# A change to a kernel

A Trainium2 kernel in Tile for eight cores. Each change is traced through the code before it is run; then its result is given, and at the end why.

## The inputs

From the reference program:

~~~python
kernel_name = 'mk_prb_d1_jaxref_r4_a3a1dd'
~~~

The reference program's inputs, by name, type and shape, before any split over the cores:

~~~text
L0_attn_x: bfloat16 [2, 2048, 256]
L0_attn_Wqk_t: bfloat16 [256, 256]
L0_attn_Wv_t: bfloat16 [256, 256]
L0_attn_Wo_t: bfloat16 [256, 256]
L0_attn_tau_t: bfloat16 [16, 1, 1]
L0_attn_Wqk_c: bfloat16 [256, 256]
L0_attn_Wv_c: bfloat16 [256, 256]
L0_attn_Wo_c: bfloat16 [256, 256]
L0_attn_tau_c: bfloat16 [8, 1, 1]
L0_attn_ln1_w: bfloat16 [256]
L0_attn_ln1_b: bfloat16 [256]
L0_attn_ln2_w: bfloat16 [256]
L0_attn_ln2_b: bfloat16 [256]
L0_attn_gamma1: bfloat16 [256]
L0_attn_gamma2: bfloat16 [256]
L0_ffn_router_W: bfloat16 [256, 8]
L0_ffn_router_b: bfloat16 [8]
L0_ffn_W1: bfloat16 [8, 256, 1024]
L0_ffn_b1: bfloat16 [8, 1024]
L0_ffn_W2: bfloat16 [8, 1024, 256]
L0_ffn_b2: bfloat16 [8, 256]
~~~

## The kernel

This version passes the check below.

~~~python
import concourse.bass as bass
import concourse.tile as tile
from concourse import mybir
from concourse.libnrt import logical_to_physical_core_id
from concourse.masks import make_identity
from concourse.kernels.custom_comms.operand import get_peer_info
dt = mybir.dt
BF, F32 = dt.bfloat16, dt.float32
A = mybir.AluOpType
AF = mybir.ActivationFunctionType
AX = mybir.AxisListType
EPS = 1e-5
ALL = [list(range(8))]
def input_shard_spec():
    head4 = ("core_b", "hbm")
    return {
        "L0_attn_x": ("core_a", None, None),
        "L0_attn_Wqk_t": (None, head4),
        "L0_attn_Wv_t": (None, head4),
        "L0_attn_tau_t": (head4, None, None),
    }
def kernel(tc, ins, outs):
    nc = tc.nc
    V, S, G, PE, SY = nc.vector, nc.scalar, nc.gpsimd, nc.tensor, nc.sync
    out = outs[0]
    x = ins["L0_attn_x"]
    from contextlib import ExitStack
    es = ExitStack()
    with es:
        cst = es.enter_context(tc.sbuf_pool(name="cst", bufs=1))
        wk = es.enter_context(tc.sbuf_pool(name="wk", bufs=2))
        ep = es.enter_context(tc.sbuf_pool(name="ep", bufs=7))
        wpl = es.enter_context(tc.sbuf_pool(name="wpl", bufs=6))
        dr = es.enter_context(tc.tile_pool(name="dram", bufs=1, space=bass.MemoryType.DRAM))
        sp_ = es.enter_context(tc.psum_pool(name="sps", bufs=3))
        op_ = es.enter_context(tc.psum_pool(name="ops", bufs=1))
        mp_ = es.enter_context(tc.psum_pool(name="mps", bufs=1))
        def chip(arm):
            rank = arm.logical % 8
            return rank, [type(arm.pa).from_phys(logical_to_physical_core_id(arm.logical - rank + r, arm.node_id_4),
                                                 node_id=arm.node_id_4) for r in range(8)]
        def ct(shape, dtype, name):
            return cst.tile(shape, dtype, name=name)
        wide = [True]
        def misc():
            if wide[0]:
                return sp_.tile([128, 1024], F32, name="sm", tag="s")[:, 0:512]
            return mp_.tile([128, 512], F32, name="misc", tag="misc")[:]
        def miscb():
            if wide[0]:
                return sp_.tile([128, 2048], BF, name="smb", tag="s")[:, 0:1024]
            return mp_.tile([128, 1024], BF, name="miscb", tag="misc")[:]
        es.enter_context(tc.manual_schedule(engines={mybir.EngineType.PE, mybir.EngineType.Activation}))
        S.preload_act_table_set("natural_log_exp_and_others")
        idf = ct([128, 128], F32, "idf")
        with tc.high_priority(offset=600):
            make_identity(nc, idf[:])
        idb = ct([128, 128], BF, "idb")
        with tc.high_priority(offset=600):
            G.tensor_copy(idb[:], idf[:])
        epst = ct([128, 1], F32, "epst")
        eps2 = ct([128, 1], F32, "eps2")
        with tc.high_priority(offset=600):
            G.memset(epst[:], EPS)
            G.memset(eps2[:], EPS * EPS + EPS)
        warm = ct([128, 512], BF, "warm")
        V.memset(warm[:], 0.0)
        snd = [ct([128, 1024], BF, f"snd{i}") for i in range(2)]
        snT = [ct([128, 16, 32], BF, f"snT{i}") for i in range(2)]
        pbat = PE.partition_id() // 4
        vp = V.partition_id() // 4
        vbat, vb4 = vp * 4, vp * 512
        xt = [ct([128, 4, 256], BF, f"xt{P}") for P in range(4)]
        xv = x.rearrange("b (P p q) d -> (b P) p q d", P=4, q=4)
        for q in (0, 2):
            SY.dma_start(out=xt[0][:, q:q + 2], in_=xv[0][:, q:q + 2])
        for P in range(1, 4):
            SY.dma_start(out=xt[P][:], in_=xv[P])
        tau4 = ct([128, 4], BF, "tau4")
        S.dma_start(out=tau4[:], in_=ins["L0_attn_tau_t"].rearrange("h a b -> (a b) h").broadcast_to([128, 4]))
        vec = [ct([4, 128], BF, f"vec{i}") for i in range(2)]
        for i, n in enumerate(("ln1_w", "ln1_b")):
            S.dma_start(out=vec[0][2 * i:2 * i + 2], in_=ins["L0_attn_" + n].rearrange("(k p) -> k p", p=128))
        wq = ct([128, 2, 64], BF, "wq")
        S.dma_start(out=wq[:], in_=ins["L0_attn_Wqk_t"].rearrange("(k p) c -> p k c", p=128))
        wv = ct([128, 2, 64], BF, "wv")
        S.dma_start(out=wv[:], in_=ins["L0_attn_Wv_t"].rearrange("(k p) c -> p k c", p=128))
        pid = SY.partition_id()
        xo = ct([128, 4, 256], BF, "xo")
        SY.dma_start(out=xo[:], in_=x.rearrange("b (P p q) d -> (b q) p P d", P=4, q=4)[bass.ds(pid % 4, 1)][0])
        for i, n in enumerate(("ln2_w", "ln2_b")):
            SY.dma_start(out=vec[1][2 * i:2 * i + 2], in_=ins["L0_attn_" + n].rearrange("(k p) -> k p", p=128))
        rw = ct([128, 2, 8], BF, "rw")
        SY.dma_start(out=rw[:], in_=ins["L0_ffn_router_W"].rearrange("(k p) c -> p k c", p=128))
        rb = ct([128, 8], BF, "rb")
        SY.dma_start(out=rb[:], in_=ins["L0_ffn_router_b"].rearrange("(o c) -> o c", o=1).broadcast_to([128, 8]))
        b1r = ct([64, 128], BF, "b1r")
        SY.dma_start(out=b1r[:], in_=ins["L0_ffn_b1"].rearrange("e (f p) -> (e f) p", p=128))
        b2 = ct([8, 256], BF, "b2")
        SY.dma_start(out=b2[:], in_=ins["L0_ffn_b2"][:, :])
        wqc = ct([128, 2, 256], BF, "wqc")
        SY.dma_start(out=wqc[:], in_=ins["L0_attn_Wqk_c"].rearrange("(k p) c -> p k c", p=128))
        wvc = ct([128, 2, 256], BF, "wvc")
        SY.dma_start(out=wvc[:], in_=ins["L0_attn_Wv_c"].rearrange("(k p) c -> p k c", p=128))
        woc = ct([128, 2, 256], BF, "woc")
        SY.dma_start(out=woc[:], in_=ins["L0_attn_Wo_c"].rearrange("(k p) c -> p k c", p=128))
        gam1 = ct([128, 256], BF, "gam1")
        SY.dma_start(out=gam1[:], in_=ins["L0_attn_gamma1"].rearrange("(o c) -> o c", o=1).broadcast_to([128, 256]))
        gam2 = ct([128, 256], BF, "gam2")
        SY.dma_start(out=gam2[:], in_=ins["L0_attn_gamma2"].rearrange("(o c) -> o c", o=1).broadcast_to([128, 256]))
        tauc = ct([128, 2], BF, "tauc")
        tcv = ins["L0_attn_tau_c"].rearrange("(v k) a b -> k (a b) v", k=4)
        for k in range(4):
            SY.dma_start(out=tauc[32 * k:32 * k + 32], in_=tcv[k].broadcast_to([32, 2]), allow_slow_non_contiguous=True)
        wo = ct([128, 4, 256], BF, "wo")
        G.memset(wo[:], 0.0)
        wov = ins["L0_attn_Wo_t"].rearrange("(R h d) c -> h d R c", h=4, d=16)
        for h in range(4):
            SY.dma_start(out=wo[32 * h:32 * h + 16], in_=wov[h])
        def busy(n):
            if not wt:
                wt.append(mp_.tile([128, 512], F32, name="misc", tag="misc"))
            for _ in range(n):
                PE.matmul(wt[0][:], lhsT=warm[:, 0:128], rhs=warm[:], start=True, stop=True)
        wt = []
        wps = misc()
        for _ in range(14):
            PE.matmul(wps, lhsT=warm[:, 0:128], rhs=warm[:], start=True, stop=True)
        def rsq(out_ap, in_ap, bias, scale=1.0):
            t = wk.tile([128, 4], F32, name="rsqt")
            n = in_ap.shape[1]
            S.activation(t[:, 0:n], in_ap, AF.Ln, bias=bias, scale=scale)
            S.activation(out_ap, t[:, 0:n], AF.Exp, scale=-0.5)
        behind = []
        def seq(op):
            with ExitStack() as order:
                if behind:
                    order.enter_context(tc.issue_after(behind[-1]))
                behind.append(op().ins)
        def moments(mv, xx, st=None, qs=range(4)):
            st = st or wk.tile([128, 4, 6], F32, name="st")
            for q in qs:
                V.bn_stats(st[:, q, :], xx[:, q, :])
            V.bn_aggr(mv[:, qs[0], :], st[:, qs[0], :])
            for q in qs[1:]:
                V.bn_aggr(mv[:, q, :], st[:, q, :])
        lnv = ct([128, 8], F32, "lnv")
        def vectors(i):
            pv = miscb()
            PE.transpose(pv[:, 0:4], vec[i][:], idb[0:4, 0:4])
            (V.tensor_copy if i else S.copy)(lnv[:, 4 * i:4 * i + 4], pv[:, 0:4])
        def lnc(i, k):
            return lnv[:, 2 * i + k:2 * i + k + 1]
        lb1 = ct([128, 2, 128], BF, "lb1")
        lb2 = ct([128, 2, 128], BF, "lb2")
        vb = ct([128, 64], F32, "vb")
        def vbias():
            pb = misc()
            for k in range(2):
                PE.matmul(pb[:, 0:64], lhsT=lb1[:, k, :], rhs=wv[:, k, :], start=(k == 0), stop=(k == 1))
            V.tensor_copy(vb[:], pb[:, 0:64])
        LT, RT, VA, LR = [], [], [], []
        for P in range(4):
            if P == 0:
                LR.append(None)
                LT.append(ct([128, 512], BF, "LT0"))
                RT.append(ct([128, 512], BF, "RT0"))
            else:
                LR.append(ct([128, 1024], BF, f"LR{P}"))
                LT.append(LR[P][:, 0:512])
                RT.append(LR[P][:, 512:1024])
            VA.append(ct([128, 4, 4, 32], BF, f"VA{P}"))
            with tc.high_priority(offset=500 if P < 1 else 0):
                G.memset(VA[P][:, :, :, 16:32], 1.0)
        Lx = [ct([128, 4, 4, 32], BF, f"Lx{i}") for i in range(2)]
        Rx = [ct([128, 4, 4, 32], BF, f"Rx{i}") for i in range(2)]
        for i in range(2):
            with tc.high_priority(offset=500):
                G.memset(Lx[i][:, :, :, 16:32], 0.0)
                G.memset(Rx[i][:, :, :, 16:32], 0.0)
                G.memset(Lx[i][:, :, :, 18:20], 1.0)
                G.memset(Rx[i][:, :, :, 16:18], 1.0)
        wp = ct([128, 2, 128], BF, "wp")
        def build_wp():
            stau = ct([128, 4], F32, "stau")
            G.tensor_scalar(stau[:], tau4[:], 1e-18, 0.5, op0=A.max, op1=A.mult)
            S.activation(stau[:], stau[:], AF.Ln)
            S.activation(stau[:], stau[:], AF.Exp, scale=0.5)
            vectors(0)
            for k in range(2):
                seq(lambda: V.scalar_tensor_tensor(
                    wp[:, k, 0:64].rearrange("p (h d) -> p h d", d=16),
                    wq[:, k, :].rearrange("p (h d) -> p h d", d=16), lnc(0, k),
                    stau[:].unsqueeze(2).broadcast_to([128, 4, 16]), op0=A.mult, op1=A.mult))
                G.tensor_scalar(wp[:, k, 64:128], wv[:, k, :], lnc(0, k), None, op0=A.mult)
            for k in range(2):
                S.copy(lb1[:, k, :], lnc(1, k).broadcast_to([128, 128]))
        mark = {}
        mvg = ct([128, 2, 4, 2], F32, "mvg")
        scg = ct([128, 2, 4], F32, "scg")
        def group():
            with tc.issue_after(mark[4]):
                for i, xx in enumerate((xt[3], xo)):
                    moments(mvg[:, i], xx)
            yield -1
            rsq(scg[:, 0, :], mvg[:, 0, :, 1], eps2[:], 1.0 + EPS)
            p3 = prep(3)
            next(p3)
            add(3, p3, 6, True)
            yield -2
            rsq(scg[:, 1, :], mvg[:, 1, :, 1], epst[:])
        def prep(P):
            if P < 3:
                mv = wk.tile([128, 4, 2], F32, name="mv")
                if P == 2:
                    with tc.issue_after(mark[0]):
                        moments(mv, xt[P])
                else:
                    st = wk.tile([128, 4, 6], F32, name="st")
                    for q in range(4):
                        seq(lambda: V.bn_stats(st[:, q, :], xt[P][:, q, :]))
                        if P == 1 and q in (0, 1):
                            yield -1
                        if q:
                            seq(lambda: V.bn_aggr(mv[:, q - 1, :], st[:, q - 1, :]))
                    if P == 0:
                        next(p1)
                    seq(lambda: V.bn_aggr(mv[:, 3, :], st[:, 3, :]))
                yield -1
                sc = wk.tile([128, 4], F32, name="sc")
                rsq(sc[:], mv[:, :, 1], eps2[:], 1.0 + EPS)
            else:
                mv, sc = mvg[:, 0], scg[:, 0, :]
            z = wk.tile([128, 4, 256], BF, name="z")
            if P > 0:
                nm = wk.tile([128, 4], F32, name="nm")
                G.tensor_tensor(nm[:], mv[:, :, 0], sc[:], op=A.mult)
                G.tensor_scalar(nm[:], nm[:], -1.0, None, op0=A.mult)
            for q in range(4):
                if P in (1, 3) or (P == 2 and q > 1):
                    zi = G.tensor_scalar(z[:, q, :], xt[P][:, q, :], sc[:, q:q + 1], nm[:, q:q + 1], op0=A.mult, op1=A.add)
                elif P == 0:
                    seq(lambda: V.tensor_scalar(z[:, q, :], xt[P][:, q, :], mv[:, q, 0:1], sc[:, q:q + 1], op0=A.subtract, op1=A.mult))
                else:
                    zi = V.tensor_scalar(z[:, q, :], xt[P][:, q, :], mv[:, q, 0:1], sc[:, q:q + 1], op0=A.subtract, op1=A.mult)
                if q == 3 and P > 1:
                    mark[P] = zi.ins
            if P == 2:
                with tc.issue_after(mark[2]):
                    for i in range(2):
                        G.memset(snd[i][:], 0.0)
                        G.memset(snT[i][:], 0.0)
            yield -1
            if P == 0:
                zT = [wk.tile([128, 512], BF, name=f"zT{k}", bufs=1) for k in range(2)]
                pz = [miscb()[:, 0:512] for k in range(2)]
            else:
                zt = wk.tile([128, 2, 512], BF, name="zT")
                zT = [zt[:, k, :] for k in range(2)]
                pzz = miscb()
                pz = [pzz[:, 0:512], pzz[:, 512:1024]]
            for k in range(2):
                for q in range(4):
                    PE.transpose(pz[k][:, q * 128:q * 128 + 128], z[:, q, k * 128:k * 128 + 128], idb[:])
            with ExitStack() as order:
                if P == 1:
                    order.enter_context(tc.issue_after(mark[0]))
                if P == 0:
                    seq(lambda: V.tensor_copy(zT[0][:], pz[0]))
                    S.copy(zT[1][:], pz[1])
                else:
                    V.tensor_copy(zt[:].rearrange("p k t -> p (k t)"), pzz)
            yield 1
            pr = misc()
            for q in range(4):
                for k in range(2):
                    PE.matmul(pr[:, q * 128:q * 128 + 128], lhsT=zT[k][:, q * 128:q * 128 + 128], rhs=wp[:, k, :],
                              start=(k == 0), stop=(k == 1))
            prv = pr.rearrange("p (q c h d) -> p q c h d", q=4, c=2, h=4)
            L, R = Lx[P % 2], Rx[P % 2]
            do = seq if P == 0 else lambda op: op()
            do(lambda: V.tensor_copy(L[:, :, :, 0:16], prv[:, :, 0]))
            sq = wk.tile([128, 16, 16], F32, name="sq")
            Lv = L[:].rearrange("p q h d -> p (q h) d")
            Rv = R[:].rearrange("p q h d -> p (q h) d")
            if P < 1:
                S.copy(R[:, :, :, 0:16], prv[:, :, 0])
            else:
                V.tensor_copy(Rv[:, :, 0:16], Lv[:, :, 0:16])
            q2 = wk.tile([128, 16], F32, name="q2")
            do(lambda: V.tensor_tensor(sq[:], Lv[:, :, 0:16], Lv[:, :, 0:16], op=A.mult))
            do(lambda: V.tensor_reduce(q2[:], sq[:], axis=AX.X, op=A.add))
            do(lambda: V.tensor_scalar(Lv[:, :, 16], q2[:], -0.5, None, op0=A.mult))
            do(lambda: V.scalar_tensor_tensor(Lv[:, :, 17], q2[:], -0.5, Lv[:, :, 16], op0=A.mult, op1=A.subtract))
            do(lambda: V.tensor_copy(Rv[:, :, 18:20], Lv[:, :, 16:18]))
            do(lambda: V.tensor_tensor(VA[P][:, :, :, 0:16], prv[:, :, 1],
                                       vb[:].rearrange("p (h d) -> p h d", h=4).unsqueeze(1).broadcast_to([128, 4, 4, 16]), op=A.add))
            yield 2
            pl = miscb()
            pr_ = miscb() if P == 0 else pl[:, 512:1024]
            for q in range(4):
                PE.transpose(pl[:, q * 128:q * 128 + 128], L[:, q].rearrange("p h d -> p (h d)"), idb[:])
            for q in range(4):
                PE.transpose(pr_[:, q * 128:q * 128 + 128], R[:, q].rearrange("p h d -> p (h d)"), idb[:])
            if P < 1:
                S.copy(LT[P][:], pl[:, 0:512])
                seq(lambda: V.tensor_copy(RT[P][:], pr_[:, 0:512]))
                mark[0] = behind[-1]
            else:
                li = V.tensor_copy(LR[P][:], pl)
                if P == 1:
                    mark[4] = li.ins
        qcb = ct([128, 256], F32, "qcb")
        vcb = ct([128, 2], F32, "vcb")
        wqc2 = ct([128, 2, 256], BF, "wqc2")
        wvc2 = ct([128, 2, 256], BF, "wvc2")
        ones = ct([128, 128], F32, "ones")
        i32 = ct([128, 32], F32, "i32")
        tcs = ct([128, 2], F32, "tcs")
        def tailw():
            vectors(1)
            yield 1
            for k in range(2):
                G.tensor_copy(lb2[:, k, :], lnc(3, k).broadcast_to([128, 128]))
            with tc.issue_after(mark[5]):
                for R4 in range(4):
                    G.tensor_mul(wo[:, R4, :], wo[:, R4, :], gam1[:])
            pb2 = misc()
            for k in range(2):
                PE.matmul(pb2[:, 0:256], lhsT=lb2[:, k, :], rhs=wqc[:, k, :], start=(k == 0), stop=(k == 1))
            V.tensor_copy(qcb[:], pb2[:, 0:256])
            yield 1
            pb3 = misc()
            for m in range(2):
                for k in range(2):
                    PE.matmul(pb3[:, m:m + 1], lhsT=wvc[:, k, m * 128:m * 128 + 128], rhs=lb2[:, k, 0:1],
                              start=(k == 0), stop=(k == 1))
            V.tensor_copy(vcb[:], pb3[:, 0:2])
            with tc.issue_after(mark[5]):
                for k in range(2):
                    G.tensor_scalar(wqc2[:, k, :], wqc[:, k, :], lnc(2, k), None, op0=A.mult)
                    G.tensor_scalar(wvc2[:, k, :], wvc[:, k, :], lnc(2, k), None, op0=A.mult)
                    G.tensor_mul(woc[:, k, :], woc[:, k, :], gam2[:])
            yield 1
            with tc.issue_after(mark[5]):
                G.tensor_scalar(tcs[:], tauc[:], 2048.0 ** -0.5, None, op0=A.mult)
                G.tensor_copy(i32[0:32, :], idf[0:32, 0:32])
                for k in range(1, 4):
                    G.tensor_copy(i32[32 * k:32 * k + 32, :], idf[32 * k:32 * k + 32, 32 * k:32 * k + 32])
                G.memset(ones[:], 0.0)
                for k in range(4):
                    G.memset(ones[32 * k:32 * k + 32, 32 * k:32 * k + 32], 1.0)
        NB, NO, SL = 16, 7, 64
        W1, W2 = ins["L0_ffn_W1"], ins["L0_ffn_W2"]
        xn = ct([128, 4, 256], F32, "xn")
        xnb = ct([128, 4, 256], BF, "xnb")
        xnT = ct([128, 2, 512], F32, "xnT")
        base = ct([128, 4, 256], F32, "base")
        gate = ct([128, 4], F32, "gate")
        posi = ct([128, 4], dt.int32, "posi")
        b1T = ct([128, NB, 8], F32, "b1T")
        exi = ct([128, NO], dt.int32, "exi")
        XD = dr.tile([NB * SL, 256], BF, name="XD")
        YD = dr.tile([NB * SL, 256], BF, name="YD")
        zer = ct([128, 256], BF, "zer")
        G.memset(zer[:], 0.0)
        XDv = XD[:].rearrange("(n p) d -> p n d", p=128)
        YDv = YD[:].rearrange("(n p) d -> n p d", p=128)
        zero_dma = SY.dma_start(out=XDv, in_=zer[:].unsqueeze(1).broadcast_to([128, NB // 2, 256])).ins
        xg = ct([128, NB // 2, 256], BF, "xg")
        xgT = ct([128, NB // 2, 2, 128], BF, "xgT")
        i8 = ct([128, 8], F32, "i8")
        rk = ct([128, 8], F32, "rk")
        triu = ct([128, 128], BF, "triu")
        oneb = ct([128, 128], BF, "oneb")
        rwf = ct([128, 2, 8], F32, "rwf")
        G.iota(i8[:], pattern=[[1, 8]], base=0, channel_multiplier=0, allow_small_or_imprecise_dtypes=True)
        G.iota(rk[:], pattern=[[-1, 8]], base=8, channel_multiplier=0, allow_small_or_imprecise_dtypes=True)
        G.memset(oneb[:], 1.0)
        G.affine_select(out=triu[:], in_=oneb[:], pattern=[[1, 128]], compare_op=A.is_gt, fill=0.0, base=0, channel_multiplier=-1)
        wtiles = {}
        worder = [(0, n) for n in range(2)]
        for n in range(0, 8 + NO + 2, 2):
            worder += [(1, m) for m in (n - 2, n - 1) if 0 <= m < 8 + NO]
            worder += [(0, m) for m in (n + 2, n + 3) if m < 8 + NO]
        wdone = min(i for i, (_, n) in enumerate(worder) if n >= 8)
        expert = {}
        def wload(which, n):
            w = wpl.tile([128, 2048], BF, name="w%d" % (which + 1), tag="w%d" % (which + 1))
            src = (W1.rearrange("e (k p) f -> e p k f", p=128), W2.rearrange("e (f p) c -> e p f c", p=128))[which]
            if n >= 8 and n not in expert:
                expert[n] = SY.value_load(exi[0:1, n - 8:n - 7], min_val=0, max_val=7)
            w = w[:].rearrange("p (k f) -> p k f", k=src.shape[2])
            SY.dma_start(out=w, in_=src[n] if n < 8 else src[bass.ds(expert[n], 1)][0])
            wtiles[which, n] = w
        def b3(ap):
            return ap.unsqueeze(2).broadcast_to([128, 4, 8])
        def b4(ap):
            return ap.unsqueeze(1).broadcast_to([128, 4, 8])
        gd = ct([128, 4, 8], F32, "gd")
        sel = ct([128, NO, 8], F32, "sel")
        def router():
            with tc.issue_after(mark[4]):
                V.tensor_copy(rwf[:], rw[:])
            nm = wk.tile([128, 4], F32, name="nm")
            with tc.issue_after(mark[3]):
                G.tensor_tensor(nm[:], mvg[:, 1, :, 0], scg[:, 1, :], op=A.mult)
            G.tensor_scalar(nm[:], nm[:], -1.0, None, op0=A.mult)
            for q in range(4):
                G.tensor_scalar(xn[:, q, :], xo[:, q, :], scg[:, 1, q:q + 1], nm[:, q:q + 1], op0=A.mult, op1=A.add)
            mark[5] = G.tensor_copy(xnb[:], xn[:]).ins
            yield -1
            for k in range(2):
                pt = misc()
                for q in range(4):
                    PE.transpose(pt[:, q * 128:q * 128 + 128], xn[:, q, k * 128:k * 128 + 128], idf[:])
                V.tensor_copy(xnT[:, k, :], pt)
                yield 1
            lg = ct([128, 4, 8], F32, "lg")
            for q0_ in (0, 2):
                plg = misc()
                for q in (q0_, q0_ + 1):
                    for k in range(2):
                        PE.matmul(plg[:, q * 8:q * 8 + 8], lhsT=xnT[:, k, q * 128:q * 128 + 128], rhs=rwf[:, k, :],
                                  start=(k == 0), stop=(k == 1))
                V.tensor_tensor(lg[:, q0_:q0_ + 2, :], plg[:, q0_ * 8:q0_ * 8 + 16].rearrange("p (q e) -> p q e", e=8),
                                rb[:].unsqueeze(1).broadcast_to([128, 2, 8]), op=A.add)
                if q0_ == 0:
                    yield 1
            mx = ct([128, 4], F32, "mx")
            V.tensor_reduce(mx[:], lg[:], axis=AX.X, op=A.max)
            V.tensor_tensor(lg[:], lg[:], b3(mx[:]), op=A.subtract)
            sc8 = ct([128, 4, 8], F32, "sc8")
            V.scalar_tensor_tensor(sc8[:], lg[:], 0.0, b4(rk[:]), op0=A.is_ge, op1=A.mult)
            V.tensor_reduce(mx[:], sc8[:], axis=AX.X, op=A.max)
            oh = ct([128, 4, 8], F32, "oh")
            V.tensor_tensor(oh[:], sc8[:], b3(mx[:]), op=A.is_equal)
            ohb = ct([128, 4, 8], BF, "ohb")
            V.tensor_copy(ohb[:], oh[:])
            yield 1
            eg = ct([128, 4, 8], F32, "eg")
            S.activation(eg[:], lg[:], AF.Exp)
            gs = ct([128, 4], F32, "gs")
            V.tensor_reduce(gs[:], eg[:], axis=AX.X, op=A.add)
            V.reciprocal(gate[:], gs[:])
            V.tensor_tensor(gd[:], oh[:], b3(gate[:]), op=A.mult)
            pc = misc()
            for q in range(4):
                for q1_ in range(q + 1):
                    PE.matmul(pc[:, q * 8:q * 8 + 8], lhsT=(triu if q1_ == q else oneb)[:], rhs=ohb[:, q1_, :],
                              start=(q1_ == 0), stop=(q1_ == q))
            for q in range(4):
                PE.matmul(pc[:, 32:40], lhsT=oneb[:], rhs=ohb[:, q, :], start=(q == 0), stop=(q == 3))
            cm = ct([128, 5, 8], F32, "cm")
            V.tensor_copy(cm[:].rearrange("p a e -> p (a e)"), pc[:, 0:40])
            cnt = cm[:, 4, :]
            cum = [ct([128, 16], F32, f"cum{i}") for i in range(4)]
            for i in range(4):
                G.memset(cum[i][:, 0:8], 0.0)
            ext = cum[0][:, 8:16]
            V.tensor_scalar(ext, cnt, float(SL), None, op0=A.is_gt)
            for i in range(2, 8):
                V.scalar_tensor_tensor(ext, cnt, float(SL * i), ext, op0=A.is_gt, op1=A.add)
            for i, sh in enumerate((1, 2, 4)):
                V.tensor_tensor(cum[i + 1][:, 8:16], cum[i][:, 8:16], cum[i][:, 8 - sh:16 - sh], op=A.add)
            ob = cum[3][:, 7:16]
            exf = ct([128, NO], F32, "exf")
            t8 = ct([128, NO, 8], F32, "t8")
            V.tensor_tensor(t8[:], ob[:, 1:9].unsqueeze(1).broadcast_to([128, NO, 8]),
                            i8[:, 0:NO].unsqueeze(2).broadcast_to([128, NO, 8]), op=A.is_le)
            V.tensor_reduce(exf[:], t8[:], axis=AX.X, op=A.add)
            V.tensor_scalar(exf[:], exf[:], 7.0, None, op0=A.min)
            V.tensor_copy(exi[:], exf[:])
            V.tensor_tensor(sel[:], i8[:].unsqueeze(1).broadcast_to([128, NO, 8]),
                            exf[:].unsqueeze(2).broadcast_to([128, NO, 8]), op=A.is_equal)
            t4 = ct([128, 4, 8], F32, "t4")
            pk = ct([128, 4, 4], F32, "pk")
            V.tensor_tensor(t4[:], cm[:, 0:4, :], oh[:], op=A.mult)
            V.tensor_reduce(pk[:, 0, :], t4[:], axis=AX.X, op=A.add)
            V.tensor_tensor(t4[:], b4(ob[:, 0:8]), oh[:], op=A.mult)
            V.tensor_reduce(pk[:, 1, :], t4[:], axis=AX.X, op=A.add)
            V.tensor_tensor(t4[:], b4(i8[:]), oh[:], op=A.mult)
            V.tensor_reduce(pk[:, 2, :], t4[:], axis=AX.X, op=A.add)
            f1 = ct([128, 4], F32, "f1")
            V.tensor_scalar(f1[:], pk[:, 0, :], float(SL), None, op0=A.is_ge)
            g0 = ct([128, 4], F32, "g0")
            V.tensor_copy(g0[:], f1[:])
            for i in range(2, 8):
                V.scalar_tensor_tensor(f1[:], pk[:, 0, :], float(SL * i), f1[:], op0=A.is_ge, op1=A.add)
            bl = ct([128, 4], F32, "bl")
            V.scalar_tensor_tensor(bl[:], f1[:], 7.0, pk[:, 1, :], op0=A.add, op1=A.add)
            V.tensor_tensor(bl[:], bl[:], pk[:, 2, :], op=A.subtract)
            V.tensor_tensor(bl[:], bl[:], g0[:], op=A.mult)
            V.tensor_tensor(bl[:], bl[:], pk[:, 2, :], op=A.add)
            V.tensor_tensor(bl[:], bl[:], f1[:], op=A.subtract)
            V.scalar_tensor_tensor(bl[:], bl[:], float(SL), pk[:, 0, :], op0=A.mult, op1=A.add)
            V.tensor_copy(posi[:], bl[:])
            sync = mybir.DependencyInfo(mybir.DependencyClass.Sync, mybir.DependencyReason.DATA)
            sc_ = []
            for q in range(4):
                si = G.indirect_dma_start(out=XD[:], out_offset=bass.IndirectOffsetOnAxis(ap=posi[:, q:q + 1], axis=0),
                                          in_=xnb[:, q, :], in_offset=None).ins
                for o in sc_:
                    tc.declare_no_dep(si, o, reason="different rows")
                tc.add_manual_dep(si, zero_dma.name, sync, reason="rows are cleared first")
                sc_.append(si)
            rb_ = SY.dma_start(out=xg[:], in_=XDv).ins
            for si in sc_:
                tc.add_manual_dep(rb_, si.name, sync, reason="all rows are in place")
            with tc.issue_after(sc_[-1]):
                for P in range(4):
                    G.memset(fr[P][:], 0.0)
            for which, n in worder[wdone:]:
                wload(which, n)
        def router_b():
            pb1 = miscb()
            PE.transpose(pb1[:, 0:64], b1r[:], idb[0:64, 0:64])
            V.tensor_copy(b1T[:, 0:8, :].rearrange("p e f -> p (e f)"), pb1[:, 0:64])
            tb = ct([128, 8, 8], F32, "tb")
            for k in range(NO):
                V.tensor_tensor(tb[:], b1T[:, 0:8, :].rearrange("p e f -> p f e"),
                                sel[:, k:k + 1, :].broadcast_to([128, 8, 8]), op=A.mult)
                V.tensor_reduce(b1T[:, 8 + k, :], tb[:], axis=AX.X, op=A.add)
            yield 1
            pgt = misc()
            for q in range(4):
                PE.transpose(pgt[0:8, q * 128:q * 128 + 128], gd[:, q, :], idf[:])
            gT = ct([8, 512], BF, "gT")
            V.tensor_copy(gT[:], pgt[0:8, :])
            yield 1
            for q2_ in range(2):
                pbb = misc()
                for i in range(2):
                    q = 2 * q2_ + i
                    PE.matmul(pbb[:, i * 256:i * 256 + 256], lhsT=gT[:, q * 128:q * 128 + 128], rhs=b2[:], start=True, stop=True)
                V.tensor_tensor(base[:, 2 * q2_:2 * q2_ + 2, :].rearrange("p q d -> p (q d)"), pbb,
                                xo[:, 2 * q2_:2 * q2_ + 2, :].rearrange("p q d -> p (q d)"), op=A.add)
                yield 1
        def moe():
            for n0 in (0, 4):
                px = miscb()
                for n in range(4):
                    for k in range(2):
                        PE.transpose(px[:, (2 * n + k) * 128:(2 * n + k) * 128 + 128],
                                     xg[:, n0 + n, k * 128:k * 128 + 128], idb[:])
                V.tensor_copy(xgT[:, n0:n0 + 4].rearrange("p n k t -> p (n k t)"), px)
                yield 1
            hTs = {}
            def up(n):
                w1 = wtiles[0, n]
                hTs[n] = wk.tile([128, 8, SL], BF, name="hT", tag="hT", bufs=6)
                ph = misc()
                for f in range(8):
                    for k in range(2):
                        PE.matmul(ph[:, f * SL:f * SL + SL], lhsT=w1[:, k, f * 128:f * 128 + 128],
                                  rhs=xgT[:, n // 2, k, (n % 2) * SL:(n % 2) * SL + SL], start=(k == 0), stop=(k == 1))
                hb = wk.tile([128, 8, SL], BF, name="hb")
                V.tensor_tensor(hb[:], ph.rearrange("p (f t) -> p f t", f=8),
                                b1T[:, n, :].unsqueeze(2).broadcast_to([128, 8, SL]), op=A.add)
                V.tensor_scalar(hTs[n][:], hb[:], 0.0, None, op0=A.max)
            def down(p):
                py = misc()
                ns = [n for n in (2 * p, 2 * p + 1) if n < 8 + NO]
                for f in range(8):
                    for n in ns:
                        j = n % 2
                        PE.matmul(py[SL * j:SL * j + SL, 0:256], lhsT=hTs[n][:, f, :],
                                  rhs=wtiles[1, n][:, f, :], start=(f == 0), stop=(f == 7), tile_position=(0, SL * j))
                ys = wk.tile([128, 256], BF, name="ys", bufs=4)
                w = SL * len(ns)
                V.tensor_copy(ys[0:w, :], py[0:w, 0:256])
                G.dma_start(out=YDv[p][0:w], in_=ys[0:w, :])
            for n in range(8 + NO):
                up(n)
                yield 1
                if n % 2 == 0 and n > 0:
                    down(n // 2 - 1)
                    yield 1
            down(NO)
            yield 1
            for q in range(4):
                G.indirect_dma_start(out=yg[:, q, :], out_offset=None, in_=YD[:],
                                     in_offset=bass.IndirectOffsetOnAxis(ap=posi[:, q:q + 1], axis=0))
        yg = ct([128, 4, 256], BF, "yg")
        fr = [ct([128, 7, 256], BF, f"fr{P}") for P in range(4)]
        vT = ct([128, 2, 512], BF, "vT")
        gacc = ct([128, 64], F32, "gacc")
        V.memset(gacc[:], 0.0)
        TPAIRS = []
        TS = {pr_: ct([128, 4, 4, 4, 128], BF, "TS%d%d" % pr_) for pr_ in TPAIRS}
        Scur, Ecur, Ocur = {}, {}, {}
        steps = [(P, J) for P in range(4) for J in range(16) if (J // 4, P) not in TPAIRS]
        def emit_S(k, keep_warm=0):
            P, J = steps[k]
            JP, Jq = J // 4, J % 4
            s = [sp_.tile([128, 1024], F32, name="s", tag="s") for _ in range(2)]
            for _ in range(keep_warm):
                PE.matmul(s[0][:, 0:512], lhsT=warm[:, 0:128], rhs=warm[:], start=True, stop=True)
            for h in (2, 0, 3, 1):
                PE.matmul(s[h // 2][:, (h % 2) * 512:(h % 2) * 512 + 512],
                          lhsT=LT[JP][32 * h:32 * h + 32, Jq * 128:Jq * 128 + 128],
                          rhs=RT[P][32 * h:32 * h + 32, :], start=True, stop=True, tile_position=(32 * h, 0))
            Scur[k] = s
        def emit_exp(k):
            e = [ep.tile([128, 1024], BF, name="e", tag="e") for _ in range(2)]
            for i in range(2):
                S.activation(e[i][:], Scur[k][i][:], AF.Exp)
            Ecur[k] = e
        def emit_AV(k):
            P, J = steps[k]
            JP, Jq = J // 4, J % 4
            first = k == 0 or steps[k - 1][0] != P
            last = k == len(steps) - 1 or steps[k + 1][0] != P
            if first:
                Ocur[P] = op_.tile([128, 512], F32, name="O", tag="O")
            O = Ocur[P]
            src = [(Pi, b) for Pi in range(P) if (Pi, P) in TPAIRS for b in range(4)] if first else []
            for h in range(4):
                PE.matmul(O[32 * h:32 * h + 32, :], lhsT=VA[JP][:, Jq, h, :],
                          rhs=Ecur[k][h // 2][:, (h % 2) * 512:(h % 2) * 512 + 512],
                          start=first, stop=last and not src, tile_position=(0, 32 * h))
            stored[P].extend(src)
            m = len(stored[P]) if last else min(len(stored[P]), 1)
            for i in range(m):
                Pi, b = stored[P].pop(0)
                for h in range(4):
                    PE.matmul(O[32 * h:32 * h + 32, :], lhsT=VA[Pi][:, b, h, :],
                              rhs=TS[(Pi, P)][:, b, h].rearrange("p q j -> p (q j)"),
                              start=False, stop=last and i == m - 1, tile_position=(0, 32 * h))
        stored = {P: [] for P in range(4)}
        def emit_T(k, half):
            P, J = steps[k]
            JP, Jq = J // 4, J % 4
            tp = miscb()
            for h in range(2):
                for b in range(4):
                    PE.transpose(tp[:, (4 * h + b) * 128:(4 * h + b) * 128 + 128],
                                 Ecur[k][half][:, h * 512 + b * 128:h * 512 + b * 128 + 128], idb[:])
            for h in range(2):
                V.tensor_copy(TS[(P, JP)][:, :, 2 * half + h, Jq, :],
                              tp[:, 512 * h:512 * h + 512].rearrange("p (b j) -> p b j", b=4))
        def finish(P, rcs):
            oT = wk.tile([128, 16, 32], F32, name="oT")
            V.transpose(oT[:].rearrange("p n d -> p (n d)"), Ocur[P][:])
            rcp = wk.tile([128, 16], F32, name="rcp")
            V.reciprocal(rcp[:], oT[:, :, 16])
            V.tensor_tensor(snT[P % 2][:, :, 0:16], oT[:, :, 0:16], rcp[:].unsqueeze(2).broadcast_to([128, 16, 16]), op=A.mult)
            tr = V.transpose(snd[P % 2][:, bass.ds(vb4, 512)], snT[P % 2][:].rearrange("p n d -> p (n d)"))
            rc = ct([128, 2, 4, 128], BF, f"rc{P}")
            with tc.collective(replica_groups=ALL, shared_outs=[rc[:]], sems=1) as cc:
                (sem,) = cc.sems
                cc.remote_dma_broadcast_einops(rc[:].rearrange("p b r c -> p (b r) c"), snd[P % 2][:], remote_sem=sem, rearrange="R p (S t) -> S p R t")
                cc.wait_inc(sem, 16, acquire=[rc[:]])
            yield -5
            if P == 3:
                busy(11)
                with tc.issue_after(tr.ins):
                    for q in range(4):
                        V.scalar_tensor_tensor(base[:, q, :], yg[:, q, :], gate[:, q:q + 1], base[:, q, :],
                                               op0=A.mult, op1=A.add)
            px = misc()
            for r in range(4):
                PE.matmul(px[:, 0:256], lhsT=rc[:, bass.ds(pbat, 1), r, :].rearrange("p o c -> p (o c)"), rhs=wo[:, r, :],
                          start=(r == 0), stop=(r == 3))
            if P == 3:
                busy(8)
            x1 = wk.tile([128, 256], F32, name="x1")
            x1s[P] = x1
            V.tensor_tensor(x1[:], px[:, 0:256], xn[:, P, :], op=A.add)
            st = wk.tile([128, 6], F32, name="st2")
            mv = wk.tile([128, 2], F32, name="mv2")
            V.bn_stats(st[:], x1[:])
            V.bn_aggr(mv[:], st[:])
            sc = wk.tile([128, 1], F32, name="sc2")
            yield 2
            rsq(sc[:], mv[:, 1:2], epst[:])
            z2 = wk.tile([128, 256], BF, name="z2")
            V.tensor_scalar(z2[:], x1[:], mv[:, 0:1], sc[:], op0=A.subtract, op1=A.mult)
            if P < 3:
                V.tensor_tensor(base[:, P, :], base[:, P, :], x1[:], op=A.add)
            yield -1
            pt = miscb()
            for k in range(2):
                PE.transpose(pt[:, k * 128:k * 128 + 128], z2[:, k * 128:k * 128 + 128], idb[:])
            z2T = wk.tile([128, 2, 128], BF, name="z2T")
            V.tensor_copy(z2T[:].rearrange("p k t -> p (k t)"), pt[:, 0:256])
            yield 1
            pq = misc()
            for k in range(2):
                PE.matmul(pq[:, 0:256], lhsT=z2T[:, k, :], rhs=wqc2[:, k, :], start=(k == 0), stop=(k == 1))
            qf = wk.tile([128, 256], BF, name="qf")
            V.tensor_tensor(qf[:], pq[:, 0:256], qcb[:], op=A.add)
            def values():
                for m in range(2):
                    for k in range(2):
                        PE.matmul(pq[:, 256 + m * 128:384 + m * 128], lhsT=wvc2[:, k, m * 128:m * 128 + 128], rhs=z2T[:, k, :],
                                  start=(k == 0), stop=(k == 1))
                for m in range(2):
                    V.tensor_scalar(vT[:, m, P * 128:P * 128 + 128], pq[:, 256 + m * 128:384 + m * 128], vcb[:, m:m + 1], None,
                                    op0=A.add)
            yield 1
            pg = pq
            for m in range(2):
                for k in range(4):
                    c0 = m * 128 + 32 * k
                    PE.matmul(pg[32 * k:32 * k + 32, m * 32:m * 32 + 32], lhsT=qf[:, c0:c0 + 32], rhs=qf[:, c0:c0 + 32],
                              start=True, stop=True, tile_position=(0, 32 * k))
            gi = V.tensor_tensor(gacc[:], gacc[:], pg[:, 0:64], op=A.add)
            last_gram.append(gi.ins)
            values()
            if P == 3:
                busy(7)
        last_gram, x1s = [], {}
        lanes = []
        def add(prio, g, ready, isprep=False, npe=0):
            lanes.append([prio, ready, g, isprep, npe])
            lanes.sort(key=lambda t: t[0])
        def stage(ln, k):
            try:
                if ln[0] <= 5:
                    with tc.high_priority(offset=40):
                        d = next(ln[2])
                else:
                    d = next(ln[2])
                ln[1] = k + abs(d)
                return d
            except StopIteration:
                lanes.remove(ln)
                return 0
        def advance(k, force=False):
            for ln in list(lanes):
                if ln[4] and ln[1] <= k:
                    ln[4] -= 1
                    stage(ln, k)
                    break
            for ln in list(lanes):
                if not ln[4] and (ln[1] <= k or (force and ln[3])):
                    if stage(ln, k) >= 0:
                        return
        p0, p1 = prep(0), prep(1)
        def first(g):
            with tc.high_priority(offset=400):
                next(g, None)
        first(p0)
        first(p0)
        first(p1)
        with tc.high_priority(offset=400):
            build_wp()
        first(p0)
        with tc.high_priority(offset=300):
            vbias()
        first(p1)
        busy(2)
        first(p0)
        first(p1)
        busy(4)
        first(p0)
        emit_S(0)
        wt.clear()
        for which, n in worder[:wdone]:
            wload(which, n)
        wide[0] = False
        next(p1)
        add(1, p1, 0, True)
        p2 = prep(2)
        next(p2)
        add(2, p2, 0, True, 1)
        add(2.5, group(), 3, npe=3)
        add(5, router(), 6, npe=1)
        add(6, tailw(), 9)
        moe_added = False
        NS = len(steps)
        for k in range(NS):
            P, J = steps[k]
            emit_exp(k)
            if k + 1 < NS:
                need = max(steps[k + 1][0], steps[k + 1][1] // 4)
                while any(l[3] and l[0] <= need for l in lanes):
                    advance(k, force=True)
                emit_S(k + 1)
            advance(k)
            if k >= NS - 4 and not lanes:
                busy(3)
            emit_AV(k)
            if not moe_added and not any(l[0] == 5 for l in lanes) and k > 6:
                add(6, router_b(), k + 1)
                add(7, moe(), max(k, 23))
                moe_added = True
            while k == NS - 1 and any(l[0] > 5 for l in lanes):
                advance(k + 64)
            if k == NS - 1 or steps[k + 1][0] != P:
                add(-1, finish(P, None), k)
        wide[0] = True
        k = NS
        while lanes:
            advance(k)
            k += 1
        with tc.issue_after(last_gram[-1]):
            V.tensor_tensor(base[:, 3, :], base[:, 3, :], x1s[3][:], op=A.add)
        gr = ct([128, 8, 64], F32, "gr")
        with tc.collective(replica_groups=ALL, shared_outs=[gr[:]], sems=1) as cc:
            (sem,) = cc.sems
            cc.remote_dma_broadcast_einops(gr[:], gacc[:], remote_sem=sem, repeat="R p f -> S p R f")
            cc.wait_inc(sem, 16, acquire=[gr[:]])
        Gm = ct([128, 64], F32, "Gm")
        V.tensor_reduce(Gm[:], gr[:, bass.ds(vbat, 4), :].rearrange("p r f -> p f r"), axis=AX.X, op=A.add)
        Gd = ct([128, 2, 32], F32, "Gd")
        V.tensor_tensor(Gd[:], Gm[:].rearrange("p (g d) -> p g d", d=32), i32[:].unsqueeze(1).broadcast_to([128, 2, 32]), op=A.mult)
        pqd = misc()
        PE.matmul(pqd[:, 0:64], lhsT=ones[:], rhs=Gd[:].rearrange("p g d -> p (g d)"), start=True, stop=True)
        busy(8)
        u = ct([128, 2, 32], F32, "u")
        V.scalar_tensor_tensor(u[:].rearrange("p g d -> p (g d)"), Gm[:], -2.0, pqd[:, 0:64], op0=A.mult, op1=A.add)
        V.tensor_tensor(u[:], u[:], tcs[:].unsqueeze(2).broadcast_to([128, 2, 32]), op=A.mult)
        um = ct([128, 2], F32, "um")
        V.tensor_reduce(um[:], u[:], axis=AX.X, op=A.min)
        us = ct([128, 2], F32, "us")
        for m in range(2):
            S.activation(u[:, m, :], u[:, m, :], AF.Exp, bias=um[:, m:m + 1], scale=-1.0, accum_out=us[:, m:m + 1])
        ur = ct([128, 2], F32, "ur")
        V.reciprocal(ur[:], us[:])
        ab = ct([128, 2, 32], BF, "ab")
        V.tensor_tensor(ab[:], u[:], ur[:].unsqueeze(2).broadcast_to([128, 2, 32]), op=A.mult)
        T = ct([128, 2, 256], BF, "T")
        for m in range(2):
            pT = misc()
            for k in range(4):
                sl = slice(32 * k, 32 * k + 32)
                PE.matmul(pT[sl, 0:256], lhsT=ab[sl, m, :], rhs=woc[sl, m, :],
                          start=True, stop=True, tile_position=(32 * k, 32 * k))
            if m:
                S.copy(T[:, m, :], pT[:, 0:256])
            else:
                V.tensor_copy(T[:, m, :], pT[:, 0:256])
        fin = ct([128, 4, 256], BF, "fin")
        for P in range(4):
            pf = misc()
            for m in range(2):
                PE.matmul(pf[:, 0:256], lhsT=vT[:, m, P * 128:P * 128 + 128], rhs=T[:, m, :], start=(m == 0), stop=(m == 1))
            V.tensor_tensor(fin[:, P, :], pf[:, 0:256], base[:, P, :], op=A.add)
        ov = out.rearrange("b (P p q) d -> P b p q d", P=4, q=4)
        for P in range(0, 4, 2):
            (SY if P else S).dma_start(out=ov[P:P + 2, 0][:, :, 0].rearrange("P p d -> p P d"), in_=fin[:, P:P + 2])
        with tc.collective(replica_groups=ALL, shared_outs=[t[:] for t in fr], sems=4) as cc:
            for arm in tc.SwitchCoreId([mybir.EngineType.Pool]):
                rank, pas = chip(arm)
                peer = get_peer_info(arm.pa, pas[0])
                for P in range(4 if rank else 0):
                    cc.remote_dma(fr[P][:, rank - 1, :], fin[:, P, :], remote_sem=cc.sems[P],
                                  pid=peer.peer_pid, routing_id=peer.peer_routing_id, dma_engine_mask=peer.peer_dma_mask)
                if rank == 0:
                    cc.wait_entry_barrier(synchronizes=[])
                    total = sum(bin(get_peer_info(pa, pas[0]).peer_dma_mask).count("1") for pa in pas[1:])
                    for P in range(4):
                        cc.wait_inc(cc.sems[P], total, acquire=[fr[P][:]])
        for P in range(4):
            SY.dma_start(out=ov[P, 0][:, 1:4], in_=fr[P][:, 0:3])
            S.dma_start(out=ov[P, 1], in_=fr[P][:, 3:7])
~~~

## The check

Each version is built for the chip and then run in the instruction-level simulator with its race detector on. The run must end, and the outputs must be finite and agree with the reference within bounds. A version can fail by a data race, a semaphore race, a deadlock, NaN or inf, wrong values, a read of memory that it has not written, or a refusal by the build. The simulator fills memory that was never written with NaN and refuses most reads of bytes that still belong to an earlier tile. Tile gives a tile its slot at its first write; tiles of one tag take their slots in the order in which the code first writes them, while other ready work may be reordered; a deadlock over slots is found when the kernel is built. The race detector takes semaphore waits and drains, with what follows from them, as order. Queue order serves between TensorE's matmuls and transposes, except in the row-tile case below; on another engine it does not order a compute instruction's write after an earlier compute instruction's read, whatever the distance. It also counts as data races, when nothing orders them, two engines on one PSUM bank and 32-partition quadrant, reads included; two matmuls from different row tiles of one tiling mode into one bank and quadrant; and two Pool instructions in which different Q7 cores both read or both write the same 16 partitions, the cores being counted from each operand's start partition. A wait on an engine's compute instruction covers its earlier compute instructions. Most reads of SBUF or PSUM bytes last written under another tensor's name are refused, padding included.

## Change 1, to the kernel above

~~~diff
--- before.py
+++ after.py
@@ -30,7 +30,7 @@
         cst = es.enter_context(tc.sbuf_pool(name="cst", bufs=1))
         wk = es.enter_context(tc.sbuf_pool(name="wk", bufs=2))
         ep = es.enter_context(tc.sbuf_pool(name="ep", bufs=7))
-        wpl = es.enter_context(tc.sbuf_pool(name="wpl", bufs=6))
+        wpl = es.enter_context(tc.sbuf_pool(name="wpl", bufs=5))
         dr = es.enter_context(tc.tile_pool(name="dram", bufs=1, space=bass.MemoryType.DRAM))
         sp_ = es.enter_context(tc.psum_pool(name="sps", bufs=3))
         op_ = es.enter_context(tc.psum_pool(name="ops", bufs=1))
@@ -507,9 +507,6 @@
             rb_ = SY.dma_start(out=xg[:], in_=XDv).ins
             for si in sc_:
                 tc.add_manual_dep(rb_, si.name, sync, reason="all rows are in place")
-            with tc.issue_after(sc_[-1]):
-                for P in range(4):
-                    G.memset(fr[P][:], 0.0)
             for which, n in worder[wdone:]:
                 wload(which, n)
         def router_b():
@@ -577,16 +574,20 @@
                     down(n // 2 - 1)
                     yield 1
             down(NO)
+            for P in range(4):
+                t = wpl.tile([128, 2048], BF, name=f"fr{P}", tag="w%d" % (P % 2 + 1))
+                fr.append(t[:, 0:1792].rearrange("p (r d) -> p r d", r=7))
+                G.memset(fr[P], 0.0)
             yield 1
             for q in range(4):
                 G.indirect_dma_start(out=yg[:, q, :], out_offset=None, in_=YD[:],
                                      in_offset=bass.IndirectOffsetOnAxis(ap=posi[:, q:q + 1], axis=0))
         yg = ct([128, 4, 256], BF, "yg")
-        fr = [ct([128, 7, 256], BF, f"fr{P}") for P in range(4)]
+        fr = []
         vT = ct([128, 2, 512], BF, "vT")
         gacc = ct([128, 64], F32, "gacc")
         V.memset(gacc[:], 0.0)
-        TPAIRS = []
+        TPAIRS = [(0, 3)]
         TS = {pr_: ct([128, 4, 4, 4, 128], BF, "TS%d%d" % pr_) for pr_ in TPAIRS}
         Scur, Ecur, Ocur = {}, {}, {}
         steps = [(P, J) for P in range(4) for J in range(16) if (J // 4, P) not in TPAIRS]
@@ -602,7 +603,10 @@
                           rhs=RT[P][32 * h:32 * h + 32, :], start=True, stop=True, tile_position=(32 * h, 0))
             Scur[k] = s
         def emit_exp(k):
-            e = [ep.tile([128, 1024], BF, name="e", tag="e") for _ in range(2)]
+            P, J = steps[k]
+            kept = (P, J // 4) in TPAIRS
+            e = [ep.tile([128, 1024], BF, name="et", tag="et", bufs=6) if kept else
+                 ep.tile([128, 1024], BF, name="e", tag="e") for _ in range(2)]
             for i in range(2):
                 S.activation(e[i][:], Scur[k][i][:], AF.Exp)
             Ecur[k] = e
@@ -620,7 +624,7 @@
                           rhs=Ecur[k][h // 2][:, (h % 2) * 512:(h % 2) * 512 + 512],
                           start=first, stop=last and not src, tile_position=(0, 32 * h))
             stored[P].extend(src)
-            m = len(stored[P]) if last else min(len(stored[P]), 1)
+            m = len(stored[P]) if last else min(len(stored[P]), int(J % 2 == 1))
             for i in range(m):
                 Pi, b = stored[P].pop(0)
                 for h in range(4):
@@ -636,9 +640,13 @@
                 for b in range(4):
                     PE.transpose(tp[:, (4 * h + b) * 128:(4 * h + b) * 128 + 128],
                                  Ecur[k][half][:, h * 512 + b * 128:h * 512 + b * 128 + 128], idb[:])
-            for h in range(2):
-                V.tensor_copy(TS[(P, JP)][:, :, 2 * half + h, Jq, :],
-                              tp[:, 512 * h:512 * h + 512].rearrange("p (b j) -> p b j", b=4))
+            V.tensor_copy(TS[(P, JP)][:, :, 2 * half:2 * half + 2, Jq, :],
+                          tp.rearrange("p (h b j) -> p b h j", h=2, b=4))
+        def mirror():
+            for k in range(12, 16):
+                for half in range(2):
+                    emit_T(k, half)
+                    yield 1
         def finish(P, rcs):
             oT = wk.tile([128, 16, 32], F32, name="oT")
             V.transpose(oT[:].rearrange("p n d -> p (n d)"), Ocur[P][:])
@@ -779,6 +787,8 @@
                     advance(k, force=True)
                 emit_S(k + 1)
             advance(k)
+            if k > 24 and k % 4 == 3:
+                advance(k)
             if k >= NS - 4 and not lanes:
                 busy(3)
             emit_AV(k)
@@ -786,8 +796,12 @@
                 add(6, router_b(), k + 1)
                 add(7, moe(), max(k, 23))
                 moe_added = True
+            kk = k + 1
             while k == NS - 1 and any(l[0] > 5 for l in lanes):
-                advance(k + 64)
+                advance(kk)
+                kk += 1
+            if k == 12:
+                add(6.5, mirror(), 13)
             if k == NS - 1 or steps[k + 1][0] != P:
                 add(-1, finish(P, None), k)
         wide[0] = True
@@ -841,7 +855,7 @@
         ov = out.rearrange("b (P p q) d -> P b p q d", P=4, q=4)
         for P in range(0, 4, 2):
             (SY if P else S).dma_start(out=ov[P:P + 2, 0][:, :, 0].rearrange("P p d -> p P d"), in_=fin[:, P:P + 2])
-        with tc.collective(replica_groups=ALL, shared_outs=[t[:] for t in fr], sems=4) as cc:
+        with tc.collective(replica_groups=ALL, shared_outs=fr, sems=4) as cc:
             for arm in tc.SwitchCoreId([mybir.EngineType.Pool]):
                 rank, pas = chip(arm)
                 peer = get_peer_info(arm.pa, pas[0])
@@ -852,7 +866,7 @@
                     cc.wait_entry_barrier(synchronizes=[])
                     total = sum(bin(get_peer_info(pa, pas[0]).peer_dma_mask).count("1") for pa in pas[1:])
                     for P in range(4):
-                        cc.wait_inc(cc.sems[P], total, acquire=[fr[P][:]])
+                        cc.wait_inc(cc.sems[P], total, acquire=[fr[P]])
         for P in range(4):
             SY.dma_start(out=ov[P, 0][:, 1:4], in_=fr[P][:, 0:3])
             S.dma_start(out=ov[P, 1], in_=fr[P][:, 3:7])
~~~

### Trace

1. Hunks in order.
 - `wpl` goes from `bufs=6` to `bufs=5`: tags w1 and w2, 4 KiB per slot.
 - The Pool memsets of `fr` leave `router`. Four `wpl` tiles named fr0..fr3, tags w1/w2 alternating, are created and memset in `moe` after `down(NO)`; `fr` starts as `[]`.
 - `TPAIRS = [(0, 3)]`: `TS` is now one tile, and `steps` drops P=3, J=0..3, so NS=60.
 - `emit_exp` puts the `e` tiles of kept steps under tag et, `bufs=6`.
 - `emit_AV` pops a stored block only at odd J.
 - `emit_T` makes one copy instead of two; new generator `mirror` runs `emit_T` for k=12..15.
 - Main loop: an extra `advance(k)` when `k > 24 and k % 4 == 3`; the final drain uses `kk`; `mirror` is added with priority 6.5, ready 13, at k=12.
 - `shared_outs` and `acquire` use the `fr` views.

2. Space. Does it still fit? Rounding each tile to 32 B per partition, cst comes to 110976 B with TS (16384) and without the old `fr` (14336). wk is 32640 B. ep is 7 × 2048 + 6 × 2048 = 26624 B. wpl is 10 × 4096 = 40960 B. The sum is 211200 B. The Trainium skill's SBUF page leaves about 208 KiB, 212992 B, usable on trn2, so about 1.8 KiB remain. A small hidden reserve could eat into that, but the printed tiles fit.

3. `fr` in `wpl`. Each view is columns 0:1792 of a 2048-column tile. `G.memset(fr[P], 0.0)` writes all of the view before any `remote_dma` or store, and the stores read only the view, so the unwritten 256 columns are never read. Slots: fr0 and fr2 take w1, fr1 and fr3 take w2. They come after all 15 loads of each tag, and the last `up` and `down(NO)` are already in the code, so the older tiles can be released. `fr` is filled before the final collective because the k=59 drain loop runs `moe` out. This closes.

4. Which tiles are kept? `kept` tests `(P, J // 4)` against (0,3): only P=0, J=12..15, that is k=12..15. Two tiles each makes eight et tiles against six slots. The pairs of k=12, 13 and 14 fill the slots, so both tiles of `emit_exp(15)` need slots given back. Each et tile is read by `emit_AV(k)` and by one `emit_T(k, half)`; a release waits for all accessors. Does `emit_T(12, 0)` come early enough? That depends on the lanes.

5. Lanes before the loop. p1 has been advanced through its transposes (remaining: projection, end). p2 has done its moments. Lanes: p1 (1, ready 0), p2 (2, ready 0, npe 1), group (2.5, ready 3, npe 3), router (5, ready 6, npe 1), tailw (6, ready 9).
 - k=0: p2 makes z through npe, then p1 projects, ready 2.
 - k=1: p2 transposes. k=2: p1 ends.
 - k=3: group moments; p2 projects, ready 5.
 - k=4: group starts p3 and adds it with priority 3, ready 6.
 - k=5: p2 ends.
 - k=6: group ends; p3 transposes, ready 7.
 - k=7: router's first stage through npe yields -1, ready 8; p3 projects, ready 9.
 - k=8: router, first `xnT` half.
 - k=9: p3 ends, in time for `emit_S(12)` at k=11.
 - k=10: router, second half. k=11: `q0_ = 0`. k=12: up to `ohb`, ready 13.
 At the end of k=12 `mirror` enters with `add(6.5, mirror(), 13)`.

6. The steps that matter. The second loop of `advance` returns after the first stage whose result is not negative.
 - k=13: router runs its last part and stops. `stage` returns 0, so `advance` returns. router_b (6, ready 14) and moe (7, ready 23) are added.
 - k=14: tailw, priority 6, ready since 9, runs `vectors(1)` and yields 1; return.
 - k=15: tailw again, `pb2`; return.
 - k=16: finish(0) yields -5 and is passed over; tailw `pb3`; return.
 - k=17: tailw ends; return.
 - k=18 onward: router_b, priority 6, goes before 6.5, with five stages.
 So the first `emit_T(12, 0)` is placed in the code no earlier than k=23. The extra `advance` needs k > 24 and does not help; the `force` path applies only to lanes with `isprep`.

7. Does a late transpose only slow things? The kernel opens `tc.manual_schedule(engines={mybir.EngineType.PE, mybir.EngineType.Activation})`, so TensorE and ScalarE keep code order. `emit_exp(15)` writes the seventh et tile and needs one of the slots of k=12..14. All six occupants still have a transpose outstanding: `for k in range(12, 16)` covers each of them. The first such transpose stands on TensorE behind `emit_AV(15)`, which multiplies by `Ecur[15]`, the output of that exp.
 The chain is: exp(15) waits for a free et slot; the slot waits for `emit_T(12, 0)`; that transpose waits in TensorE order behind `emit_AV(15)`; `emit_AV(15)` waits for exp(15). This is a cycle.
 `emit_S(16)` also sits in it. With three slots of tag s and two tiles per step, its second tile takes the slot of S(15)'s first tile, which only exp(15) releases.

8. Could another order break the cycle? Reordering of other ready work applies to VectorE and Pool; here both ends are on held engines. The mapping of slots does not matter either, as every one of the six has an unfinished `emit_T` transpose of its own. The cycle is present on every schedule.

9. Remaining places. `emit_T`'s copy has out `[:, :, 2h:2h+2, Jq, :]` as p, b, h, j and in `rearrange("p (h b j) -> p b h j")`: shapes 128×4×2×128 on both sides, SBUF written from one PSUM input on VectorE, which is legal. TS values: `L` carries (v, hi, lo, 1, 1) and `R` carries (v, 1, 1, hi, lo), so the score is symmetric and the transposed block is the missing P=3, J=0..3 part. Pops happen at J=5, 7, 9 and 11, four blocks, all before the last step. The `kk` drain rises by one a trip and ends. These close.

10. Weighing. Space is narrow but fits by the printed sizes, and the values and `fr` handling hold up. The certain fault is the slot cycle: eight et tiles in six slots while `mirror` is held back behind router, tailw and router_b. A deadlock over slots is found when the kernel is built, so the forecast is a deadlock.

Verdict before the run: it deadlocks (chance of passing: 5 in 100).

### Result

The version deadlocked.

~~~text
concourse.bass_interp.DeadlockException: Deadlock detected!
Tile w1_410 (needed by I-411, InstDMACopy from kernel.py::394) is waiting for a slot of tag 'w1' (without tag= or offset=, a tile's tag is its name) of pool 'wpl' (bufs=5); all of that tag's slots are held by w1_396, w1_398, w1_400, w1_402, w1_408.
Tile w2_422 (needed by I-423, InstDMACopy from kernel.py::394) is waiting for a slot of tag 'w2' (without tag= or offset=, a tile's tag is its name) of pool 'wpl' (bufs=5); all of that tag's slots are held by w2_404, w2_406, w2_412, w2_414, w2_420.
Tile et_1042 (needed by I-1044, InstActivation from kernel.py::611) is waiting for a slot of tag 'et' (without tag= or offset=, a tile's tag is its name) of pool 'ep' (bufs=6); all of that tag's slots are held by et_1025, et_1026, et_799, et_800, et_829, et_830.
Tile s_1046 (needed by I-1049, InstMatmult from kernel.py::601) is waiting for a slot of tag 's' (without tag= or offset=, a tile's tag is its name) of pool 'sps' (bufs=3); all of that tag's slots are held by s_1029, s_1030, s_1047.
If the tiles on a line above must be live at the same time, raise bufs= for their tag or give some of them another tag.
Core 0, ins I-417, InstDMACopy from kernel.py::394 deadlocked waiting for instruction I-411, InstDMACopy from kernel.py::394 to start in instruction I-417
Core 0, ins I-419, InstDMACopy from kernel.py::394 deadlocked waiting for instruction I-417, InstDMACopy from kernel.py::394 to start in instruction I-419
Core 0, ins I-975, InstDMACopy from kernel.py::394 deadlocked waiting for instruction I-973, InstDMACopy from kernels/tile_own_5
~~~

## Trying a fix

Steps 4, 6 and 7 found this: et_1042 belongs to `emit_exp(15)`, and the six holders are the pairs of steps 12 to 14; the line for s_1046 is its companion. A repair needs eight et slots; two taken from tag e keep the space.

~~~diff
--- before.py
+++ after.py
@@ -30,5 +30,5 @@
         cst = es.enter_context(tc.sbuf_pool(name="cst", bufs=1))
         wk = es.enter_context(tc.sbuf_pool(name="wk", bufs=2))
-        ep = es.enter_context(tc.sbuf_pool(name="ep", bufs=7))
+        ep = es.enter_context(tc.sbuf_pool(name="ep", bufs=5))
         wpl = es.enter_context(tc.sbuf_pool(name="wpl", bufs=5))
         dr = es.enter_context(tc.tile_pool(name="dram", bufs=1, space=bass.MemoryType.DRAM))
@@ -606,5 +606,5 @@
             P, J = steps[k]
             kept = (P, J // 4) in TPAIRS
-            e = [ep.tile([128, 1024], BF, name="et", tag="et", bufs=6) if kept else
+            e = [ep.tile([128, 1024], BF, name="et", tag="et", bufs=8) if kept else
                  ep.tile([128, 1024], BF, name="e", tag="e") for _ in range(2)]
             for i in range(2):
~~~

All eight kept tiles have slots, so `mirror` may come late; it still ends long before step 49 reads `TS`. Tag e needs only two slots to progress, because `emit_AV(k - 1)` precedes `emit_exp(k)`. The `ep` pool stays at 13 × 2048 B. The extra `advance` never falls on a step where `finish` holds `pq` open. What remains at risk is what the deadlock hid: the `fr` views in `wpl` slots and the weight loads with five slots. Chance of passing: 77 in 100.

The patched version passed the check.

The pass confirms that eight slots for tag et end the wait, and that the rest of the change, which the deadlock had hidden, meets the check with `wpl` at `bufs=5`; it was not run on a chip. The patch cures the fault for the check. It adds no ordering edge and keeps `mirror` where it was. The try's "A repair needs eight et slots" holds only for that placement: with both transposes of step 12 written ahead of `emit_exp(15)`, and those tiles so released, six slots would not close this cycle. It gives up two slots of tag e.

## Why change 1 failed

The rule is that a slot is freed only after all of its tile's readers, while `manual_schedule` holds ScalarE and TensorE to code order. Before the change `TPAIRS` was empty and nothing called `emit_T`: the only reader of an exponential tile was `emit_AV(k)`, written soon after its exp and ahead of the next one. No reader was left to a lane.

On a chip. The build stops while the instructions are being ordered, so no program exists and nothing reaches a chip.

The trace in hindsight. The forecast of the trace was right, and steps 4 to 7 decided it. Step 6's bound of `k=23` holds; counting the stages of `finish(0)` as well puts the first transpose at `k=27`. Step 7 is false in one detail: of S(16), "its second tile takes the slot of S(15)'s first tile". The order `(2, 0, 3, 1)` writes the second tile first, so the first tile is the one left waiting. The cycle stands.

Step 3 did not foresee the weight-load waits that the message also lists. They were consequences, since the patched version passes with `bufs=5` in `wpl`. Step 2's doubt about a hidden reserve is settled too: the patched version keeps the total of 211200 B, and it fits.

To carry over. When a tile gains a late reader placed by a priority queue, count the tiles alive until that reader is emitted against `bufs`, and trace whether the engine with fixed order can reach the reader before the next tile of the tag is written.
